# A change to a kernel

A Trainium2 kernel in raw Bass. Each change is traced through the code before it is run; then its result is given, and at the end why.

## The inputs

From the reference program:

~~~python
kernel_name = 'mk_adaln_ffn_d2_seqx_r8_55b6e7'
~~~

The reference program's inputs, by name, type and shape:

~~~text
x: float32 [128, 32, 512]
itok_B_2_6: int32 [128]
itok_B_4_50: int32 [128]
L0_cond_W_gate: float32 [1376, 512]
L0_cond_W_up: float32 [1376, 512]
L0_cond_W_down: float32 [512, 1376]
L0_cond_A_gate: float32 [1, 16, 16, 512]
L0_cond_B_gate: float32 [1, 16, 1376, 16]
L0_cond_A_up: float32 [1, 16, 16, 512]
L0_cond_B_up: float32 [1, 16, 1376, 16]
L0_cond_A_down: float32 [1, 16, 16, 1376]
L0_cond_B_down: float32 [1, 16, 512, 16]
L0_ffn_weight: float32 [512, 512]
L0_ffn_bias: float32 [512]
L1_cond_A: float32 [64, 512, 16]
L1_cond_B: float32 [64, 16, 512]
L1_ffn_lora_A: float32 [8, 16, 512]
L1_ffn_lora_B: float32 [8, 512, 16]
L1_ffn_W: float32 [512, 512]
L1_ffn_bias: float32 [512]
L1_ffn_lora_weights: float32 [8]
~~~

## The kernel

This version passes the check below. Parts that the changes do not touch are left out, as marked.

~~~python
from contextlib import ExitStack
import numpy as np
import concourse.bass as bass
from concourse import mybir
BATCH, SEQ, H = 128, 32, 512
F = 1376
RANK = 16
R0, R1 = 16, 64
N_LORA = 8
P = 128
TOKENS = BATCH * SEQ
G = TOKENS // P
GB = P // SEQ
KC = H // P
CHUNKS = [(1024, 352), (0, 512), (512, 512)]
BLOCKS = [(f, min(P, F - f)) for f in range(0, F, P)]
NBLK = len(BLOCKS)
CHUNK_BLOCKS = [range(8, 11), range(0, 4), range(4, 8)]
NC = len(CHUNKS)
T_AT = CHUNKS[0][1]
RING_LAG = [0, -1, 1]
ACT_SLOT = [0, 1, 0]
ACTT_SLOT = [0, 4, 0]
AW = KC * 2 * RANK
ADW = NBLK * RANK
GR = GB * RANK
GW = F + 2 * GR
GU_BANK = [(0, 1), (2, 0), (1, 2)]
MW = H + GR
MH = MW // 2
# ... lines 31 to 33 left out
ROWS_RING = 3
f32 = mybir.dt.float32
f32r = mybir.dt.float32r
i32 = mybir.dt.int32
ALU = mybir.AluOpType
ACT = mybir.ActivationFunctionType
def constants():
    p = np.arange(P)
    ident = np.eye(P, dtype=np.float32)
    own = (p[:, None] // SEQ == np.arange(GR)[None, :] // RANK) * np.float32(LORA0_SCALE)
    own_tok = np.concatenate([own, own], axis=1).astype(np.float32)
    own_row = (p[:, None] // (2 * RANK) == p[None, :] // SEQ).astype(np.float32)
    idx = np.zeros((P, 11), np.float32)
    for b in range(GB):
        idx[:, b] = RANK * ((p % GR) // RANK == b)
        idx[:, 5 + b] = RANK * (p // (2 * RANK) == b)
    idx[:, 4] = idx[:, 9] = p % RANK
    idx[:, 10] = p
    return np.concatenate([ident, own_tok, own_row, idx], axis=1).astype(np.float32)
CONST_W = 3 * P + 11
def build_adaln_ffn(nc, xT, x, wgu, signT, wd, bd, btab, atab, la, lbT, lw, w1T, a1, b1tab,
                    bias0, bias1, id0, id1, consts, sb_table, c_table, out):
    ctx = ExitStack()
    with ctx:
        base = (nc.sbuf_base + 31) // 32 * 32
        cursor = [base]
        def place(name, shape, dtype, at=None):
            n = 4 * int(np.prod(shape[1:]))
            n = (n + 31) // 32 * 32
            if at is None:
                at = cursor
            t = nc.alloc_sbuf_tensor_at(name, shape, dtype, offset=at[0])
            at[0] += n
            return t
# ... lines 68 to 71 left out
        down_at = [cursor[0]]
        down_sb = place("down_sb", [P, NBLK, 2, MW], f32r)
        down_end = cursor[0]
        xT_raw = place("xT_raw", [P, KC, P], f32)
        xT_sb = place("xT_sb", [P, KC, 2, P], f32r)
        a_raw = place("a_raw", [P, GB, AW + ADW], f32)
        t_own = place("t_own", [P, 2, 2, GR], f32)
        tT_sb = place("tT_sb", [P, 2, 2, P], f32r)
        loop_at = [cursor[0]]
        b_raw = place("b_raw", [P, 1024], f32)
        b_sb = [place(f"b_sb{c}", [P, 2 * w], f32r) for c, (_, w) in enumerate(CHUNKS)]
        b_end = cursor[0]
        x_sb = place("x_sb", [P, H], f32)
        x1T_sb = place("x1T_sb", [P, KC, 2, P], f32r)
        act_sb = place("act_sb", [P, 2, 512], f32)
        actT_sb = place("actT_sb", [P, 8, 2, P], f32r)
        td_own = place("td_own", [P, 2, GR], f32)
# ... lines 89 to 94 left out
        c_sb = place("c_sb", [P, 2, H], f32r)
        b1_raw = place("b1_raw", [P, GB, KC * RANK], f32)
        b1_sb = place("b1_sb", [P, KC, GB, 2, RANK], f32r)
        loop_end = cursor[0]
        bias_sb = place("bias_sb", [P, 2, H], f32)
        const_sb = place("const_sb", [P, CONST_W], f32)
        idx_rows = place("idx_rows", [P, 2, G], i32)
        idx_feat = place("idx_feat", [P, 2, BATCH], i32)
        now = place("now", [P, 2 * GB + 4], i32)
        now_a, now_b1 = now[:, 0:GB], now[:, GB:2 * GB]
        now_b, now_sb, now_c, zero = (now[:, 2 * GB + n:2 * GB + n + 1] for n in range(4))
        assert cursor[0] <= nc.sbuf_usable_end, (cursor[0], nc.sbuf_usable_end)
        ident = const_sb[:, 0:P]
        own_tok = const_sb[:, P:2 * P]
        own_row = const_sb[:, 2 * P:3 * P]
        idx_c = const_sb[:, 3 * P:CONST_W]
        wg_a = wg_sb[:, :, :, F:GW].rearrange("p h k (b r) -> p h b k r", b=GB)
        down_a = down_sb[:, :, :, H:MW].rearrange("p n h (b r) -> p h b n r", b=GB)
        def in_place(name, shape, at):
            whole = nc.alloc_sbuf_tensor_at(name + "_raw", shape, f32, offset=at[0])
            return whole, place(name + "_lo", shape, f32r, at)
# ... lines 116 to 139 left out
        wd_hi = nc.alloc_sbuf_tensor_at("wd_hi", [P, KC, F], f32r, offset=wu_at)
        def bank(name):
            return ctx.enter_context(nc.psum_tensor(name, [P, 512], f32))
        gu_ps = [bank("gu0_ps"), bank("gu1_ps"), bank("gu2_ps")]
        y_ps = [bank("y0_ps"), bank("y1_ps")]
        actT_ps, x1T_ps, mix_ps = bank("actT_ps"), bank("x1T_ps"), bank("mix_ps")
        t1_ps, tdT_ps, tT_ps = mix_ps[:, 0:2 * P], mix_ps[:, 0:P], mix_ps[:, 2 * P:4 * P]
        out_ps = x1T_ps
        ring_ps = [y_ps[0], y_ps[1], actT_ps, x1T_ps]
        def sem(name):
            return ctx.enter_context(nc.semaphore(name))
        names = ("const_in", "bias_in", "id_in", "sign_in", "bd_in", "la_in", "lb_in", "w1_in",
                 "sign_done", "wd_hi", "wd_lo", "bd_hi", "bd_lo", "la_hi", "la_lo", "lb_scaled", "lb_hi", "lb_lo",
                 "ids_done", "dve_step", "down_mm", "down_hi", "down_lo", "sbd_mm", "sbd_out", "weff_mm", "weff_sum",
                 "weff_hi", "weff_lo", "a1_hi", "a1_lo", "c_mm", "c_out", "w_hi", "w_lo", "silu_ready")
        S = {n: sem("pro_" + n) for n in names}
# ... lines 156 to 158 left out
        wu_in = [sem(f"pro_wu_in{k}") for k in range(KC)]
        rows_free = [sem(f"pro_rows_free{k}") for k in range(ROWS_RING)]
        names = ("xT_in", "xT_hi", "xT_lo", "x_in", "x_biased", "gate_mm", "up_mm", "silu_done", "act_done",
                 "act_tr", "actT_hi", "actT_lo", "down_mm", "a_in", "a_hi", "a_lo", "ad_hi", "ad_lo", "t_mm",
                 "t_masked", "t_tr", "tT_hi", "tT_lo", "td_masked", "td_tr", "tdT_hi", "tdT_lo", "y_mm", "x1_done",
                 "x1_tr", "x1T_hi", "x1T_lo", "x1_biased", "b1_in", "b1_hi", "b1_lo", "t1_mm", "t1_added", "t1_masked",
                 "t1_hi", "t1_lo", "c_in", "c_hi", "c_lo", "out_mm", "out_done", "stored", "b_in", "b_hi", "b_lo",
                 "sbd_in", "sbd_hi", "sbd_lo", "idx", "idx_a")
        L = {n: sem(n) for n in names}
        block = ctx.enter_context(nc.Block())
        def after(engine, semaphore, count):
            if not isinstance(count, int) or count > 0:
                engine.wait_ge(semaphore, count)
        def hi(t):
            return t.bitcast(f32)
        def rows_stored(engine):
            for k in range(ROWS_RING):
                engine.wait_ge(rows_free[k], 16 * len(range(k, 10, ROWS_RING)))
        @block.sync
        def _(sp):
# ... lines 179 to 203 left out
            def load_xT(g):
                after(sp, L["xT_lo"], g)
                sp.dma_start(xT_raw[:], xT[bass.ds(g * P, P), :].rearrange("p (k t) -> p k t", k=KC)
                             ).then_inc(L["xT_in"], 16)
            def load_x(g):
                after(sp, L["stored"], 16 * g)
                sp.dma_start(x_sb[:], x[bass.ds(g * P, P), :]).then_inc(L["x_in"], 16)
            def store(g):
                sp.wait_ge(L["out_done"], g + 1)
                sp.dma_start(out[bass.ds(g * P, P), :], x_sb[:]).then_inc(L["stored"], 16)
            load_xT(1)
            sp.wait_ge(S["down_mm"], NBLK)
# ... lines 216 to 223 left out
            store(G - 1)
            sp.wait_ge(L["stored"], 16 * G)
        @block.gpsimd
        def _(pool):
            pool.dma_start(const_sb[:], consts).then_inc(S["const_in"], 16)
            pool.dma_start(id_raw[:, 0, :], id0.to_broadcast([P, BATCH])).then_inc(S["id_in"], 16)
            pool.dma_start(id_raw[:, 1, :], id1.to_broadcast([P, BATCH])).then_inc(S["id_in"], 16)
            nc.gpsimd.memset(zero, 0).then_inc(S["ids_done"], 1)
            pool.wait_ge(S["ids_done"], 5)
            def gather(dst, index, table, signal):
                nc.gpsimd.indirect_dma_start(
                    out=dst, out_offset=None, in_=table,
                    in_offset=bass.IndirectOffsetOnAxis(ap=index, axis=0)).then_inc(signal, 16)
            def gather_a(g):
                after(pool, L["ad_lo"], g)
                nc.gpsimd.tensor_copy(now_a, idx_feat[:, 0, bass.ds(g * GB, GB)]).then_inc(L["idx_a"], 1)
                pool.wait_ge(L["idx_a"], 1)
                pool.sem_clear(L["idx_a"])
                for b in range(GB):
                    gather(a_raw[:, b, :], now_a[:, b:b + 1], atab, L["a_in"])
            def indices(g, prev, nxt):
                n = 0
                if nxt is not None:
                    after(pool, L["b_lo"], nxt * NC)
                    nc.gpsimd.tensor_copy(now_b, idx_rows[:, 0, bass.ds(nxt, 1)]).then_inc(L["idx"], 1)
                    n += 1
                if g is not None:
                    after(pool, L["sbd_lo"], g)
                    nc.gpsimd.tensor_copy(now_sb, idx_rows[:, 0, bass.ds(g, 1)]).then_inc(L["idx"], 1)
                    after(pool, L["b1_lo"], g)
                    nc.gpsimd.tensor_copy(now_b1, idx_feat[:, 1, bass.ds(g * GB, GB)]).then_inc(L["idx"], 1)
                    n += 2
                if prev is not None:
                    after(pool, L["out_mm"], prev)
                    nc.gpsimd.tensor_copy(now_c, idx_rows[:, 1, bass.ds(prev, 1)]).then_inc(L["idx"], 1)
                    n += 1
                pool.wait_ge(L["idx"], n)
                pool.sem_clear(L["idx"])
            def gather_b(g, c):
                if c > 0:
                    pool.wait_ge(L["b_lo"], g * NC + c)
                    nc.gpsimd.tensor_tensor(now_b, now_b, zero, ALU.add).then_inc(L["idx"], 1)
                    pool.wait_ge(L["idx"], 1)
                    pool.sem_clear(L["idx"])
                gather(b_raw[:, 0:2 * CHUNKS[c][1]], now_b, btab[c], L["b_in"])
            def add_bias0(g):
                pool.wait_ge(L["x_in"], 16 * g + 16)
                nc.gpsimd.tensor_tensor(x_sb[:], x_sb[:], bias_sb[:, 0, :], ALU.add).then_inc(L["x_biased"], 1)
            def add_bias1(g):
                pool.wait_ge(L["x1_tr"], g + 1)
                nc.gpsimd.tensor_tensor(x_sb[:], x_sb[:], bias_sb[:, 1, :], ALU.add).then_inc(L["x1_biased"], 1)
            def step(g, prev, nxt):
                indices(g, prev, nxt)
# ... lines 277 to 291 left out
                    add_bias1(prev)
                if nxt is not None:
                    gather_b(nxt, 2)
            gather_a(0)
            pool.dma_start(bias_sb[:, 0, :], bias0.to_broadcast([P, H])).then_inc(S["bias_in"], 16)
            pool.dma_start(bias_sb[:, 1, :], bias1.to_broadcast([P, H])).then_inc(S["bias_in"], 16)
            nc.gpsimd.tensor_copy(now_b, idx_rows[:, 0, 0:1]).then_inc(L["idx"], 1)
            pool.wait_ge(L["idx"], 1)
            pool.sem_clear(L["idx"])
            pool.wait_ge(S["sbd_mm"], 2)
            for c in range(NC):
                gather_b(0, c)
            pool.wait_ge(S["down_mm"], NBLK)
            rows_stored(pool)
            pool.wait_ge(S["bias_in"], 32)
            step(0, None, 1)
            with pool.Fori(1, G - 1) as g:
# ... lines 309 to 312 left out
        def _(act):
            def copy(o, i):
                return nc.scalar.copy(o, i)
            def split_xT(g):
                act.wait_ge(L["xT_in"], 16 * g + 16)
                after(act, L["up_mm"], g * NC)
                copy(xT_sb[:, :, 0, :], xT_raw[:]).then_inc(L["xT_hi"], 1)
            def split_a(g):
                act.wait_ge(L["a_in"], 16 * GB * g + 16 * GB)
                after(act, L["t_mm"], g)
                copy(wg_a[:, 0], a_raw[:, :, 0:AW].rearrange("p b (k r) -> p b k r", k=KC)).then_inc(L["a_hi"], 1)
            def split_ad(g):
                act.wait_ge(L["a_in"], 16 * GB * g + 16 * GB)
                after(act, L["down_mm"], g * NC)
                copy(down_a[:, 0], a_raw[:, :, AW:].rearrange("p b (n r) -> p b n r", n=NBLK)).then_inc(L["ad_hi"], 1)
            def split_b(g, c):
                act.wait_ge(L["b_in"], 16 * (g * NC + c) + 16)
                after(act, L["up_mm"], (g - 1) * NC + c + 1)
                copy(b_sb[c][:], b_raw[:, 0:2 * CHUNKS[c][1]]).then_inc(L["b_hi"], 1)
            def split_sbd(g):
                act.wait_ge(L["sbd_in"], 16 * g + 16)
                after(act, L["y_mm"], g)
                copy(sbd_sb[:], row_raw[:]).then_inc(L["sbd_hi"], 1)
            def split_b1(g):
                act.wait_ge(L["b1_in"], 16 * GB * g + 16 * GB)
                after(act, L["t1_mm"], g)
                copy(b1_sb[:, :, :, 0, :].rearrange("p k b r -> p b k r"),
                     b1_raw[:].rearrange("p b (k r) -> p b k r", k=KC)).then_inc(L["b1_hi"], 1)
            def split_c(g):
                act.wait_ge(L["c_in"], 16 * g + 16)
                copy(c_sb[:, 0, :], c_raw[:]).then_inc(L["c_hi"], 1)
            def silu(g, c):
                w = CHUNKS[c][1]
                act.wait_ge(L["gate_mm"], g * NC + c + 1)
                after(act, L["act_tr"], g * NC + RING_LAG[c])
                nc.scalar.activation(act_sb[:, ACT_SLOT[c], 0:w], gu_ps[GU_BANK[c][0]][:, 0:w], ACT.Silu
                                     ).then_inc(L["silu_done"], 1)
            def split_actT(g, c):
                n = len(CHUNK_BLOCKS[c])
                act.wait_ge(L["act_tr"], g * NC + c + 1)
                after(act, L["down_mm"], g * NC + RING_LAG[c])
                copy(actT_sb[:, ACTT_SLOT[c]:ACTT_SLOT[c] + n, 0, :],
                     actT_ps[:, 0:n * P].rearrange("p (n t) -> p n t", n=n)).then_inc(L["actT_hi"], 1)
            def split_t(g):
                act.wait_ge(L["t_tr"], g + 1)
                after(act, L["up_mm"], g * NC)
                copy(tT_sb[:, 0, :, :], tT_ps.rearrange("p (u t) -> p u t", u=2)).then_inc(L["tT_hi"], 1)
            def split_td(g):
                act.wait_ge(L["td_tr"], g + 1)
                after(act, L["y_mm"], g)
                copy(tdT_sb[:, 0, :], tdT_ps).then_inc(L["tdT_hi"], 1)
            def split_x1(g):
                act.wait_ge(L["x1_tr"], g + 1)
                after(act, L["t1_mm"], g)
                copy(x1T_sb[:, :, 0, :], x1T_ps[:].rearrange("p (k t) -> p k t", k=KC)).then_inc(L["x1T_hi"], 1)
            def split_up(c):
                f, w = CHUNKS[c]
                for k in range(KC):
                    act.wait_ge(wu_in[k], 16)
                    copy(wu_sb[:, 0, k, f:f + w], wu_raw[:, k, f:f + w]).then_inc(S["w_hi"], 1)
            def split_t1(g):
                act.wait_ge(L["t1_masked"], g + 1)
                after(act, L["out_mm"], g)
                copy(t1_sb[:, 0, :], t1_sum[:]).then_inc(L["t1_hi"], 1)
            def step(g, prev, nxt):
                if g is not None:
# ... lines 379 to 411 left out
            def split_a1(n):
                act.wait_ge(a1_in[n // 4], 16)
                after(act, S["c_mm"], n - A1_RING + 1)
                copy(a1_hi[:, n % A1_RING, :, :], a1_raw[:, n, :, :]).then_inc(S["a1_hi"], 1)
            def split_wd(k):
                act.wait_ge(wd_in[k], 16)
                copy(wd_hi[:, k, :], wd_raw[:, k, :]).then_inc(S["wd_hi"], 1)
            def rows_slot(n):
                after(act, rows_free[n % ROWS_RING], 16 * (n // ROWS_RING))
                return rows_out[:, n % ROWS_RING, :]
# ... lines 422 to 444 left out
            for n, (_, m) in enumerate(BLOCKS):
                act.wait_ge(S["down_mm"], n + 1)
                copy(down_sb[0:m, n, 0, 0:H], ring_ps[(KC + 10 + n) % 4][0:m, :]).then_inc(S["down_hi"], 1)
                if n < KC:
                    act.wait_ge(wg_in[n], 16)
                    copy(wg_sb[:, 0, n, 0:F], wg_raw[:, n, 0:F]).then_inc(S["w_hi"], 1)
                if n == 4:
                    split_xT(0)
# ... lines 453 to 455 left out
                if n == 7:
                    act.wait_ge(S["const_in"], 16)
                    nc.scalar.activation(mix_ps[:, 0:1], ident[:, 0:1], ACT.Silu).then_inc(S["silu_ready"], 1)
            split_up(0)
            rows_stored(act)
# ... lines 461 to 470 left out
        def _(dve):
            def lo(o, whole, high):
                return nc.vector.tensor_tensor(o, whole, hi(high), ALU.subtract)
            steps = [0]
            def link(instruction):
                steps[0] += 1
                instruction.then_inc(S["dve_step"], 1)
                dve.wait_ge(S["dve_step"], steps[0])
            def split_xT(g):
                dve.wait_ge(L["xT_hi"], g + 1)
                lo(xT_sb[:, :, 1, :], xT_raw[:], xT_sb[:, :, 0, :]).then_inc(L["xT_lo"], 1)
            def split_a(g):
                dve.wait_ge(L["a_hi"], g + 1)
                lo(wg_a[:, 1], a_raw[:, :, 0:AW].rearrange("p b (k r) -> p b k r", k=KC), wg_a[:, 0]
                   ).then_inc(L["a_lo"], 1)
            def split_ad(g):
                dve.wait_ge(L["ad_hi"], g + 1)
                lo(down_a[:, 1], a_raw[:, :, AW:].rearrange("p b (n r) -> p b n r", n=NBLK), down_a[:, 0]
                   ).then_inc(L["ad_lo"], 1)
            def split_b(g, c):
                dve.wait_ge(L["b_hi"], g * NC + c + 1)
                lo(b_sb[c][GR:, :], b_raw[GR:, 0:2 * CHUNKS[c][1]], b_sb[c][GR:, :]).then_inc(L["b_lo"], 1)
            def split_sbd(g):
                dve.wait_ge(L["sbd_hi"], g + 1)
                lo(sbd_sb[GR:, :], row_raw[GR:, :], sbd_sb[GR:, :]).then_inc(L["sbd_lo"], 1)
            def split_b1(g):
                dve.wait_ge(L["b1_hi"], g + 1)
                lo(b1_sb[:, :, :, 1, :].rearrange("p k b r -> p b k r"),
                   b1_raw[:].rearrange("p b (k r) -> p b k r", k=KC),
                   b1_sb[:, :, :, 0, :].rearrange("p k b r -> p b k r")).then_inc(L["b1_lo"], 1)
            def split_c(g):
                dve.wait_ge(L["c_hi"], g + 1)
                lo(c_sb[:, 1, :], c_raw[:], c_sb[:, 0, :]).then_inc(L["c_lo"], 1)
            def gated(g, c):
                w = CHUNKS[c][1]
                dve.wait_ge(L["up_mm"], g * NC + c + 1)
                dve.wait_ge(L["silu_done"], g * NC + c + 1)
                a = act_sb[:, ACT_SLOT[c], 0:w]
                nc.vector.tensor_tensor(a, a, gu_ps[GU_BANK[c][1]][:, 0:w], ALU.mult).then_inc(L["act_done"], 1)
            def split_actT(g, c):
                n, at = len(CHUNK_BLOCKS[c]), ACTT_SLOT[c]
                dve.wait_ge(L["actT_hi"], g * NC + c + 1)
                lo(actT_sb[:, at:at + n, 1, :], actT_ps[:, 0:n * P].rearrange("p (n t) -> p n t", n=n),
                   actT_sb[:, at:at + n, 0, :]).then_inc(L["actT_lo"], 1)
            def own_t(g):
                dve.wait_ge(L["t_mm"], g + 1)
                after(dve, L["t_tr"], g)
                t = gu_ps[0][:, T_AT:T_AT + 2 * GR].rearrange("p (b u r) -> p u b r", b=GB, u=2)
                for d in range(2):
                    last = nc.vector.tensor_tensor(t_own[:, :, d, :].rearrange("p u (b r) -> p u b r", b=GB), t,
                                                   own_tok.rearrange("p (u b r) -> p u b r", u=2, b=GB), ALU.mult)
                last.then_inc(L["t_masked"], 1)
            def split_t(g):
                dve.wait_ge(L["tT_hi"], g + 1)
                lo(tT_sb[:, 1, :, :], tT_ps.rearrange("p (u t) -> p u t", u=2), tT_sb[:, 0, :, :]
                   ).then_inc(L["tT_lo"], 1)
            def own_td(g):
                dve.wait_ge(L["down_mm"], g * NC + NC)
                after(dve, L["td_tr"], g)
                for d in range(2):
                    last = nc.vector.tensor_tensor(td_own[:, d, :], y_ps[1][:, H - MH:MH], own_tok[:, 0:GR], ALU.mult)
                last.then_inc(L["td_masked"], 1)
            def split_td(g):
                dve.wait_ge(L["tdT_hi"], g + 1)
                lo(tdT_sb[:, 1, :], tdT_ps, tdT_sb[:, 0, :]).then_inc(L["tdT_lo"], 1)
            def add_y(g):
                dve.wait_ge(L["y_mm"], g + 1)
                dve.wait_ge(L["x_biased"], g + 1)
                nc.vector.tensor_tensor(x_sb[:, 0:MH], x_sb[:, 0:MH], y_ps[0][:, 0:MH], ALU.add)
                nc.vector.tensor_tensor(x_sb[:, MH:H], x_sb[:, MH:H], y_ps[1][:, 0:H - MH],
                                        ALU.add).then_inc(L["x1_done"], 1)
            def split_x1(g):
                dve.wait_ge(L["x1T_hi"], g + 1)
                lo(x1T_sb[:, :, 1, :], x1T_ps[:].rearrange("p (k t) -> p k t", k=KC), x1T_sb[:, :, 0, :]
                   ).then_inc(L["x1T_lo"], 1)
            def split_up(c):
                f, w = CHUNKS[c]
                for k in range(KC):
                    dve.wait_ge(S["w_hi"], KC + c * KC + k + 1)
                    lo(wu_sb[:, 1, k, f:f + w], wu_raw[:, k, f:f + w], wu_sb[:, 0, k, f:f + w]
                       ).then_inc(S["w_lo"], 1)
            def own_t1(g):
                dve.wait_ge(L["t1_mm"], g + 1)
                nc.vector.tensor_copy(t1_sum[:], t1_ps[:, 0:P]).then_inc(L["t1_added"], 1)
                dve.wait_ge(L["t1_added"], 2 * g + 1)
                nc.vector.tensor_tensor(t1_sum[:], t1_sum[:], t1_ps[:, P:2 * P], ALU.add).then_inc(L["t1_added"], 1)
                dve.wait_ge(L["t1_added"], 2 * g + 2)
                nc.vector.tensor_tensor(t1_sum[:], t1_sum[:], own_row, ALU.mult).then_inc(L["t1_masked"], 1)
            def split_t1(g):
                dve.wait_ge(L["t1_hi"], g + 1)
                lo(t1_sb[:, 1, :], t1_sum[:], t1_sb[:, 0, :]).then_inc(L["t1_lo"], 1)
            def add_out(g):
                dve.wait_ge(L["out_mm"], g + 1)
                dve.wait_ge(L["x1_biased"], g + 1)
                nc.vector.tensor_tensor(x_sb[:], x_sb[:], out_ps[:], ALU.add).then_inc(L["out_done"], 1)
            def step(g, prev, nxt):
                if g is not None:
# ... lines 568 to 609 left out
            link(nc.vector.tensor_scalar(lw_sb[:, 1:2], lw_sb[:, 0:1], LORA1_SCALE, None, ALU.mult))
            nc.vector.tensor_scalar(lb_raw[:], lb_raw[:], lw_sb[:, 1:2], None, ALU.mult).then_inc(S["lb_scaled"], 1)
            dve.wait_ge(S["la_hi"], 1)
            lo(la_lo[:], la_raw[:], la_hi[:]).then_inc(S["la_lo"], 1)
            dve.wait_ge(S["lb_hi"], 1)
            lo(lb_lo[:], lb_raw[:], lb_hi[:]).then_inc(S["lb_lo"], 1)
            def split_a1(n):
                dve.wait_ge(S["a1_hi"], n + 1)
                lo(a1_lo[:, n, :, :], a1_raw[:, n, :, :], a1_hi[:, n % A1_RING, :, :]).then_inc(S["a1_lo"], 1)
            dve.wait_ge(S["w1_in"], 16)
            for k in range(KC + 1):
# ... lines 621 to 624 left out
                if k > 0:
                    dve.wait_ge(S["weff_hi"], k)
                    lo(weff_lo[:, k - 1, :], weff_raw[:, k - 1, :], weff_hi[:, k - 1, :]).then_inc(S["weff_lo"], 1)
                if k == KC - 1:
                    split_a1(0)
# ... lines 630 to 633 left out
            for n, count in enumerate((R0, R1)):
                link(nc.vector.tensor_scalar(id_f[:, n, :], id_raw[:, n, :], float(count - 1), 0.0, ALU.min, ALU.max))
                nc.vector.tensor_scalar(idx_feat[:, n, :], id_f[:, n, :], float(P), idx_c[:, 10:11],
                                        ALU.mult, ALU.add).then_inc(S["ids_done"], 1)
                own = id_f[:, n, :].rearrange("p (g b) -> p b g", b=GB)
                link(nc.vector.tensor_scalar(id_acc[:, n, :], own[:, 0, :], idx_c[:, 5 * n:5 * n + 1],
                                             idx_c[:, 5 * n + 4:5 * n + 5], ALU.mult, ALU.add))
                for b in range(1, GB):
                    to = idx_rows if b == GB - 1 else id_acc
                    last = nc.vector.scalar_tensor_tensor(to[:, n, :], own[:, b, :], idx_c[:, 5 * n + b:5 * n + b + 1],
                                                          id_acc[:, n, :], ALU.mult, ALU.add)
                    if b < GB - 1:
                        link(last)
                last.then_inc(S["ids_done"], 1)
            for n in range(A1_RING, 8):
                split_a1(n)
            dve.wait_ge(S["bd_hi"], 1)
            lo(bd_lo[:], bd_raw[:], bd_hi[:]).then_inc(S["bd_lo"], 1)
            for k in range(KC):
                dve.wait_ge(S["wd_hi"], k + 1)
                lo(wd_lo[:, k, :], wd_raw[:, k, :], wd_hi[:, k, :]).then_inc(S["wd_lo"], 1)
            for n, (_, m) in enumerate(BLOCKS):
                dve.wait_ge(S["down_hi"], n + 1)
                lo(down_sb[0:m, n, 1, 0:H], ring_ps[(KC + 10 + n) % 4][0:m, :], down_sb[0:m, n, 0, 0:H]
                   ).then_inc(S["down_lo"], 1)
                if n < KC:
                    dve.wait_ge(S["w_hi"], n + 1)
                    lo(wg_sb[:, 1, n, 0:F], wg_raw[:, n, 0:F], wg_sb[:, 0, n, 0:F]).then_inc(S["w_lo"], 1)
                if n == 4:
                    split_xT(0)
# ... lines 664 to 677 left out
        def _(pe):
            def product(o, terms, signal, start=True, stop=True, check=True):
                for n, (w, m) in enumerate(terms):
                    last = nc.tensor.matmul(o, w, m, start=start and n == 0, stop=stop and n == len(terms) - 1,
                                            skip_group_check=not check)
                return last.then_inc(signal, 1) if signal is not None else last
            THREE = ((0, 0), (0, 1), (1, 0))
            def first(g):
                return isinstance(g, int) and g == 0
            def gate(g, c):
                f, w = CHUNKS[c]
                if c == 0:
                    pe.wait_ge(L["xT_lo"], g + 1)
                    pe.wait_ge(L["a_lo"], g + 1)
                    if first(g):
                        pe.wait_ge(S["w_lo"], KC)
                    after(pe, L["act_done"], g * NC - 1)
                    w += 2 * GR
                elif c == 1:
                    after(pe, L["act_done"], g * NC)
                else:
                    pe.wait_ge(L["act_done"], g * NC + 1)
                last = product(gu_ps[GU_BANK[c][0]][:, 0:w], [(xT_sb[:, k, a, :], wg_sb[:, b, k, f:f + w])
                                                             for k in range(KC) for a, b in THREE], None)
                if c == 0:
                    last.then_inc(L["t_mm"], 1)
            def up(g, c):
                f, w = CHUNKS[c]
                if first(g):
                    pe.wait_ge(S["w_lo"], KC + (c + 1) * KC)
                after(pe, L["silu_done"], g * NC + c)
                product(gu_ps[GU_BANK[c][1]][:, 0:w], [(xT_sb[:, k, a, :], wu_sb[:, b, k, f:f + w])
                                                       for k in range(KC) for a, b in THREE], None)
            def lora(g, c, u):
                w = CHUNKS[c][1]
                if c == 0 and u == 0:
                    pe.wait_ge(L["tT_lo"], g + 1)
                if u == 0:
                    pe.wait_ge(L["b_lo"], g * NC + c + 1)
                product(gu_ps[GU_BANK[c][u]][:, 0:w], [(tT_sb[:, a, u, :], b_sb[c][:, u * w:(u + 1) * w])
                                                       for a in range(2)],
                        L[("gate_mm", "up_mm")[u]], start=False, check=False)
            def t_transpose(g):
                if first(g):
                    pe.wait_ge(S["silu_ready"], 1)
                pe.wait_ge(L["t_masked"], g + 1)
                after(pe, L["tT_lo"], g)
                for u in range(2):
                    last = nc.tensor.transpose(tT_ps[:, u * P:(u + 1) * P],
                                               t_own[:, u, :, :].rearrange("p d r -> p (d r)"), ident)
                last.then_inc(L["t_tr"], 1)
            def act_transpose(g, c):
                pe.wait_ge(L["act_done"], g * NC + c + 1)
                after(pe, L["actT_lo"], g * NC + c)
                if first(g) and c == 0:
                    pe.wait_ge(S["down_lo"], NBLK)
                for n, blk in enumerate(CHUNK_BLOCKS[c]):
                    m = BLOCKS[blk][1]
                    last = nc.tensor.transpose(actT_ps[0:m, n * P:(n + 1) * P],
                                               act_sb[:, ACT_SLOT[c], n * P:n * P + m], ident)
                last.then_inc(L["act_tr"], 1)
            def down(g, c):
                pe.wait_ge(L["actT_lo"], g * NC + c + 1)
                if c == 0:
                    pe.wait_ge(L["ad_lo"], g + 1)
                    after(pe, L["x1_done"], g)
                for n, blk in enumerate(CHUNK_BLOCKS[c]):
                    m = BLOCKS[blk][1]
                    for a, b in THREE:
                        for half in range(2):
                            last = nc.tensor.matmul(
                                y_ps[half][:, 0:MH], actT_sb[0:m, ACTT_SLOT[c] + n, a, :],
                                down_sb[0:m, blk, b, half * MH:(half + 1) * MH],
                                start=c == 0 and n == 0 and (a, b) == (0, 0),
                                stop=c == NC - 1 and n == len(CHUNK_BLOCKS[c]) - 1 and (a, b) == (1, 0))
                last.then_inc(L["down_mm"], 1)
            def td_transpose(g):
                pe.wait_ge(L["td_masked"], g + 1)
                after(pe, L["t1_added"], 2 * g)
                nc.tensor.transpose(tdT_ps, td_own[:].rearrange("p d r -> p (d r)"), ident).then_inc(L["td_tr"], 1)
            def down_lora(g):
                pe.wait_ge(L["tdT_lo"], g + 1)
                pe.wait_ge(L["sbd_lo"], g + 1)
                for a in range(2):
                    for half, (c0, c1) in enumerate(((0, MH), (MH, H))):
                        last = nc.tensor.matmul(y_ps[half][:, 0:c1 - c0], tdT_sb[:, a, :], sbd_sb[:, c0:c1],
                                                start=False, stop=a == 1, skip_group_check=True)
                last.then_inc(L["y_mm"], 1)
            def x1_transpose(g):
                pe.wait_ge(L["x1_done"], g + 1)
                after(pe, L["out_done"], g)
                for k in range(KC):
                    last = nc.tensor.transpose(x1T_ps[:, k * P:(k + 1) * P], x_sb[:, k * P:(k + 1) * P], ident)
                last.then_inc(L["x1_tr"], 1)
            def t1_product(g):
                pe.wait_ge(L["x1T_lo"], g + 1)
                pe.wait_ge(L["b1_lo"], g + 1)
                product(t1_ps, [(b1_sb[:, k, :, :, :].rearrange("p b h r -> p (b h r)"),
                                 x1T_sb[:, k, :, :].rearrange("p h t -> p (h t)"))
                                for k in range(KC)], L["t1_mm"])
            def out_product(g):
                pe.wait_ge(L["t1_lo"], g + 1)
                pe.wait_ge(L["c_lo"], g + 1)
                product(out_ps[:], [(t1_sb[:, a, :], c_sb[:, b, :]) for a, b in THREE], L["out_mm"])
            def step(g, prev, nxt):
                if g is not None:
                    gate(g, 0)
                    up(g, 0)
                    t_transpose(g)
                if prev is not None:
                    down(prev, 2)
                if g is not None:
                    lora(g, 0, 0)
                    lora(g, 0, 1)
                    gate(g, 1)
                    lora(g, 1, 0)
                if prev is not None:
                    td_transpose(prev)
                if g is not None:
                    act_transpose(g, 0)
                    up(g, 1)
                    lora(g, 1, 1)
                if prev is not None:
                    down_lora(prev)
                if g is not None:
                    gate(g, 2)
                    lora(g, 2, 0)
                    act_transpose(g, 1)
                if prev is not None:
                    x1_transpose(prev)
                if g is not None:
                    down(g, 0)
                    up(g, 2)
                    lora(g, 2, 1)
                if prev is not None:
                    t1_product(prev)
                if g is not None:
                    down(g, 1)
                    act_transpose(g, 2)
                if prev is not None:
# ... lines 818 to 855 left out
def kernel(**inputs):
# ... lines 857 to 861 left out
    gate_b = v["L0_cond_B_gate"][0].transpose(0, 2, 1).reshape(R0 * RANK, F)
    up_b = v["L0_cond_B_up"][0].transpose(0, 2, 1).reshape(R0 * RANK, F)
# ... lines 864 to 868 left out
    arrays = {
        "xT": x.reshape(G, P, KC, P).transpose(0, 3, 2, 1).reshape(G * P, H),
        "x": x,
        "wgu": np.stack([feat(v["L0_cond_W_gate"].T), feat(v["L0_cond_W_up"].T)], axis=1).reshape(P, 2 * KC, F),
        "signT": feat(v["L0_ffn_weight"].T),
        "wd": feat(v["L0_cond_W_down"]),
        "bd": feat(v["L0_cond_B_down"][0].transpose(1, 0, 2).reshape(H, R0 * RANK)),
        **{f"btab{c}": np.concatenate([gate_b[:, f:f + w], up_b[:, f:f + w]], axis=1)
           for c, (f, w) in enumerate(CHUNKS)},
        "atab": np.concatenate([a_rows, ad_rows], axis=1),
        "la": v["L1_ffn_lora_A"].reshape(N_LORA * RANK, H),
        "lbT": v["L1_ffn_lora_B"].transpose(0, 2, 1).reshape(N_LORA * RANK, H),
        "lw": np.repeat(v["L1_ffn_lora_weights"], RANK).reshape(P, 1),
        "w1T": feat(v["L1_ffn_W"].T),
# ... lines 883 to 892 left out
    args = {n: nc.dram_tensor(f"in_{n}", a.shape, mybir.dt.from_np(a.dtype), kind="ExternalInput").ap()
            for n, a in arrays.items()}
    args["btab"] = [args.pop(f"btab{c}") for c in range(NC)]
    args["sb_table"] = nc.dram_tensor("sb_table", (R0 * RANK, H), f32, kind="Internal").ap()
    args["c_table"] = nc.dram_tensor("c_table", (R1 * RANK, H), f32, kind="Internal").ap()
    args["out"] = nc.dram_tensor("out_x", (TOKENS, H), f32, kind="ExternalOutput").ap()
# ... lines 899 to 902 left out
~~~

## The check

Each version is built for the chip and then run in the instruction-level simulator with its race detector on. The run must end, and the outputs must be finite and agree with the reference within bounds. A version can fail by a data race, a semaphore race, a deadlock, NaN or inf, wrong values, a read of memory that it has not written, or a refusal by the build. The simulator fills memory that was never written with NaN and refuses most reads of bytes that still belong to an earlier tile.

## Change 1, to the kernel above

~~~diff
--- before.py
+++ after.py
@@ -21,6 +21,7 @@
 RING_LAG = [0, -1, 1]
 ACT_SLOT = [0, 1, 0]
 ACTT_SLOT = [0, 4, 0]
+B_SLOT = [0, 1, 0]
 AW = KC * 2 * RANK
 ADW = NBLK * RANK
 GR = GB * RANK
@@ -43,14 +44,15 @@
     own = (p[:, None] // SEQ == np.arange(GR)[None, :] // RANK) * np.float32(LORA0_SCALE)
     own_tok = np.concatenate([own, own], axis=1).astype(np.float32)
     own_row = (p[:, None] // (2 * RANK) == p[None, :] // SEQ).astype(np.float32)
-    idx = np.zeros((P, 11), np.float32)
+    idx = np.zeros((P, 12), np.float32)
     for b in range(GB):
         idx[:, b] = RANK * ((p % GR) // RANK == b)
         idx[:, 5 + b] = RANK * (p // (2 * RANK) == b)
     idx[:, 4] = idx[:, 9] = p % RANK
     idx[:, 10] = p
+    idx[:, 11] = R0 * RANK * (p // GR)
     return np.concatenate([ident, own_tok, own_row, idx], axis=1).astype(np.float32)
-CONST_W = 3 * P + 11
+CONST_W = 3 * P + 12
 def build_adaln_ffn(nc, xT, x, wgu, signT, wd, bd, btab, atab, la, lbT, lw, w1T, a1, b1tab,
                     bias0, bias1, id0, id1, consts, sb_table, c_table, out):
     ctx = ExitStack()
@@ -75,11 +77,11 @@
         xT_raw = place("xT_raw", [P, KC, P], f32)
         xT_sb = place("xT_sb", [P, KC, 2, P], f32r)
         a_raw = place("a_raw", [P, GB, AW + ADW], f32)
-        t_own = place("t_own", [P, 2, 2, GR], f32)
-        tT_sb = place("tT_sb", [P, 2, 2, P], f32r)
+        t_own = place("t_own", [P, 2, GR], f32)
+        tT_sb = place("tT_sb", [P, 2, P], f32r)
         loop_at = [cursor[0]]
-        b_raw = place("b_raw", [P, 1024], f32)
-        b_sb = [place(f"b_sb{c}", [P, 2 * w], f32r) for c, (_, w) in enumerate(CHUNKS)]
+        b_raw = place("b_raw", [P, 2, 512], f32)
+        b_sb = [place(f"b_sb{c}", [P, 2, w], f32r) for c, (_, w) in enumerate(CHUNKS)]
         b_end = cursor[0]
         x_sb = place("x_sb", [P, H], f32)
         x1T_sb = place("x1T_sb", [P, KC, 2, P], f32r)
@@ -98,11 +100,11 @@
         loop_end = cursor[0]
         bias_sb = place("bias_sb", [P, 2, H], f32)
         const_sb = place("const_sb", [P, CONST_W], f32)
-        idx_rows = place("idx_rows", [P, 2, G], i32)
+        idx_rows = place("idx_rows", [P, 3, G], i32)
         idx_feat = place("idx_feat", [P, 2, BATCH], i32)
-        now = place("now", [P, 2 * GB + 4], i32)
+        now = place("now", [P, 2 * GB + 5], i32)
         now_a, now_b1 = now[:, 0:GB], now[:, GB:2 * GB]
-        now_b, now_sb, now_c, zero = (now[:, 2 * GB + n:2 * GB + n + 1] for n in range(4))
+        now_b, now_sb, now_c, zero, now_b2 = (now[:, 2 * GB + n:2 * GB + n + 1] for n in range(5))
         assert cursor[0] <= nc.sbuf_usable_end, (cursor[0], nc.sbuf_usable_end)
         ident = const_sb[:, 0:P]
         own_tok = const_sb[:, P:2 * P]
@@ -143,7 +145,7 @@
         gu_ps = [bank("gu0_ps"), bank("gu1_ps"), bank("gu2_ps")]
         y_ps = [bank("y0_ps"), bank("y1_ps")]
         actT_ps, x1T_ps, mix_ps = bank("actT_ps"), bank("x1T_ps"), bank("mix_ps")
-        t1_ps, tdT_ps, tT_ps = mix_ps[:, 0:2 * P], mix_ps[:, 0:P], mix_ps[:, 2 * P:4 * P]
+        t1_ps, tdT_ps, tT_ps = mix_ps[:, 0:2 * P], mix_ps[:, 0:P], mix_ps[:, 2 * P:3 * P]
         out_ps = x1T_ps
         ring_ps = [y_ps[0], y_ps[1], actT_ps, x1T_ps]
         def sem(name):
@@ -162,7 +164,7 @@
                  "act_tr", "actT_hi", "actT_lo", "down_mm", "a_in", "a_hi", "a_lo", "ad_hi", "ad_lo", "t_mm",
                  "t_masked", "t_tr", "tT_hi", "tT_lo", "td_masked", "td_tr", "tdT_hi", "tdT_lo", "y_mm", "x1_done",
                  "x1_tr", "x1T_hi", "x1T_lo", "x1_biased", "b1_in", "b1_hi", "b1_lo", "t1_mm", "t1_added", "t1_masked",
-                 "t1_hi", "t1_lo", "c_in", "c_hi", "c_lo", "out_mm", "out_done", "stored", "b_in", "b_hi", "b_lo",
+                 "t1_hi", "t1_lo", "c_in", "c_hi", "c_lo", "out_mm", "out_done", "stored", "b_in0", "b_in1", "b_hi", "b_lo",
                  "sbd_in", "sbd_hi", "sbd_lo", "idx", "idx_a")
         L = {n: sem(n) for n in names}
         block = ctx.enter_context(nc.Block())
@@ -229,7 +231,7 @@
             pool.dma_start(id_raw[:, 0, :], id0.to_broadcast([P, BATCH])).then_inc(S["id_in"], 16)
             pool.dma_start(id_raw[:, 1, :], id1.to_broadcast([P, BATCH])).then_inc(S["id_in"], 16)
             nc.gpsimd.memset(zero, 0).then_inc(S["ids_done"], 1)
-            pool.wait_ge(S["ids_done"], 5)
+            pool.wait_ge(S["ids_done"], 6)
             def gather(dst, index, table, signal):
                 nc.gpsimd.indirect_dma_start(
                     out=dst, out_offset=None, in_=table,
@@ -245,7 +247,7 @@
                 n = 0
                 if nxt is not None:
                     after(pool, L["b_lo"], nxt * NC)
-                    nc.gpsimd.tensor_copy(now_b, idx_rows[:, 0, bass.ds(nxt, 1)]).then_inc(L["idx"], 1)
+                    nc.gpsimd.tensor_copy(now_b, idx_rows[:, 2, bass.ds(nxt, 1)]).then_inc(L["idx"], 1)
                     n += 1
                 if g is not None:
                     after(pool, L["sbd_lo"], g)
@@ -260,12 +262,12 @@
                 pool.wait_ge(L["idx"], n)
                 pool.sem_clear(L["idx"])
             def gather_b(g, c):
-                if c > 0:
-                    pool.wait_ge(L["b_lo"], g * NC + c)
-                    nc.gpsimd.tensor_tensor(now_b, now_b, zero, ALU.add).then_inc(L["idx"], 1)
+                if c == 2:
+                    pool.wait_ge(L["b_lo"], g * NC + 1)
+                    nc.gpsimd.tensor_tensor(now_b2, now_b, zero, ALU.add).then_inc(L["idx"], 1)
                     pool.wait_ge(L["idx"], 1)
                     pool.sem_clear(L["idx"])
-                gather(b_raw[:, 0:2 * CHUNKS[c][1]], now_b, btab[c], L["b_in"])
+                gather(b_raw[:, B_SLOT[c], 0:CHUNKS[c][1]], now_b2 if c == 2 else now_b, btab[c], L[f"b_in{B_SLOT[c]}"])
             def add_bias0(g):
                 pool.wait_ge(L["x_in"], 16 * g + 16)
                 nc.gpsimd.tensor_tensor(x_sb[:], x_sb[:], bias_sb[:, 0, :], ALU.add).then_inc(L["x_biased"], 1)
@@ -295,7 +297,7 @@
             gather_a(0)
             pool.dma_start(bias_sb[:, 0, :], bias0.to_broadcast([P, H])).then_inc(S["bias_in"], 16)
             pool.dma_start(bias_sb[:, 1, :], bias1.to_broadcast([P, H])).then_inc(S["bias_in"], 16)
-            nc.gpsimd.tensor_copy(now_b, idx_rows[:, 0, 0:1]).then_inc(L["idx"], 1)
+            nc.gpsimd.tensor_copy(now_b, idx_rows[:, 2, 0:1]).then_inc(L["idx"], 1)
             pool.wait_ge(L["idx"], 1)
             pool.sem_clear(L["idx"])
             pool.wait_ge(S["sbd_mm"], 2)
@@ -326,9 +328,12 @@
                 after(act, L["down_mm"], g * NC)
                 copy(down_a[:, 0], a_raw[:, :, AW:].rearrange("p b (n r) -> p b n r", n=NBLK)).then_inc(L["ad_hi"], 1)
             def split_b(g, c):
-                act.wait_ge(L["b_in"], 16 * (g * NC + c) + 16)
+                if c == 1:
+                    act.wait_ge(L["b_in1"], 16 * g + 16)
+                else:
+                    act.wait_ge(L["b_in0"], 32 * g + (16 if c == 0 else 32))
                 after(act, L["up_mm"], (g - 1) * NC + c + 1)
-                copy(b_sb[c][:], b_raw[:, 0:2 * CHUNKS[c][1]]).then_inc(L["b_hi"], 1)
+                copy(b_sb[c][:, 0, :], b_raw[:, B_SLOT[c], 0:CHUNKS[c][1]]).then_inc(L["b_hi"], 1)
             def split_sbd(g):
                 act.wait_ge(L["sbd_in"], 16 * g + 16)
                 after(act, L["y_mm"], g)
@@ -356,7 +361,7 @@
             def split_t(g):
                 act.wait_ge(L["t_tr"], g + 1)
                 after(act, L["up_mm"], g * NC)
-                copy(tT_sb[:, 0, :, :], tT_ps.rearrange("p (u t) -> p u t", u=2)).then_inc(L["tT_hi"], 1)
+                copy(tT_sb[:, 0, :], tT_ps).then_inc(L["tT_hi"], 1)
             def split_td(g):
                 act.wait_ge(L["td_tr"], g + 1)
                 after(act, L["y_mm"], g)
@@ -489,7 +494,7 @@
                    ).then_inc(L["ad_lo"], 1)
             def split_b(g, c):
                 dve.wait_ge(L["b_hi"], g * NC + c + 1)
-                lo(b_sb[c][GR:, :], b_raw[GR:, 0:2 * CHUNKS[c][1]], b_sb[c][GR:, :]).then_inc(L["b_lo"], 1)
+                lo(b_sb[c][:, 1, :], b_raw[:, B_SLOT[c], 0:CHUNKS[c][1]], b_sb[c][:, 0, :]).then_inc(L["b_lo"], 1)
             def split_sbd(g):
                 dve.wait_ge(L["sbd_hi"], g + 1)
                 lo(sbd_sb[GR:, :], row_raw[GR:, :], sbd_sb[GR:, :]).then_inc(L["sbd_lo"], 1)
@@ -516,14 +521,12 @@
                 dve.wait_ge(L["t_mm"], g + 1)
                 after(dve, L["t_tr"], g)
                 t = gu_ps[0][:, T_AT:T_AT + 2 * GR].rearrange("p (b u r) -> p u b r", b=GB, u=2)
-                for d in range(2):
-                    last = nc.vector.tensor_tensor(t_own[:, :, d, :].rearrange("p u (b r) -> p u b r", b=GB), t,
-                                                   own_tok.rearrange("p (u b r) -> p u b r", u=2, b=GB), ALU.mult)
-                last.then_inc(L["t_masked"], 1)
+                nc.vector.tensor_tensor(t_own[:].rearrange("p u (b r) -> p u b r", b=GB), t,
+                                        own_tok.rearrange("p (u b r) -> p u b r", u=2, b=GB), ALU.mult
+                                        ).then_inc(L["t_masked"], 1)
             def split_t(g):
                 dve.wait_ge(L["tT_hi"], g + 1)
-                lo(tT_sb[:, 1, :, :], tT_ps.rearrange("p (u t) -> p u t", u=2), tT_sb[:, 0, :, :]
-                   ).then_inc(L["tT_lo"], 1)
+                lo(tT_sb[:, 1, :], tT_ps, tT_sb[:, 0, :]).then_inc(L["tT_lo"], 1)
             def own_td(g):
                 dve.wait_ge(L["down_mm"], g * NC + NC)
                 after(dve, L["td_tr"], g)
@@ -645,6 +648,9 @@
                     if b < GB - 1:
                         link(last)
                 last.then_inc(S["ids_done"], 1)
+            dve.wait_ge(S["ids_done"], 5)
+            nc.vector.tensor_scalar(idx_rows[:, 2, :], idx_rows[:, 0, :], 1.0, idx_c[:, 11:12], ALU.mult, ALU.add
+                                    ).then_inc(S["ids_done"], 1)
             for n in range(A1_RING, 8):
                 split_a1(n)
             dve.wait_ge(S["bd_hi"], 1)
@@ -708,24 +714,24 @@
                 after(pe, L["silu_done"], g * NC + c)
                 product(gu_ps[GU_BANK[c][1]][:, 0:w], [(xT_sb[:, k, a, :], wu_sb[:, b, k, f:f + w])
                                                        for k in range(KC) for a, b in THREE], None)
-            def lora(g, c, u):
+            def lora(g, c):
                 w = CHUNKS[c][1]
-                if c == 0 and u == 0:
+                if c == 0:
                     pe.wait_ge(L["tT_lo"], g + 1)
-                if u == 0:
-                    pe.wait_ge(L["b_lo"], g * NC + c + 1)
-                product(gu_ps[GU_BANK[c][u]][:, 0:w], [(tT_sb[:, a, u, :], b_sb[c][:, u * w:(u + 1) * w])
-                                                       for a in range(2)],
-                        L[("gate_mm", "up_mm")[u]], start=False, check=False)
+                pe.wait_ge(L["b_lo"], g * NC + c + 1)
+                for n, (a, b) in enumerate(THREE):
+                    for u, done in ((0, "gate_mm"), (1, "up_mm")):
+                        rows = slice(u * GR, (u + 1) * GR)
+                        last = nc.tensor.matmul(gu_ps[GU_BANK[c][u]][:, 0:w], tT_sb[rows, a, :], b_sb[c][rows, b, :],
+                                                start=False, stop=n == 2, skip_group_check=True)
+                        if n == 2:
+                            last.then_inc(L[done], 1)
             def t_transpose(g):
                 if first(g):
                     pe.wait_ge(S["silu_ready"], 1)
                 pe.wait_ge(L["t_masked"], g + 1)
                 after(pe, L["tT_lo"], g)
-                for u in range(2):
-                    last = nc.tensor.transpose(tT_ps[:, u * P:(u + 1) * P],
-                                               t_own[:, u, :, :].rearrange("p d r -> p (d r)"), ident)
-                last.then_inc(L["t_tr"], 1)
+                nc.tensor.transpose(tT_ps, t_own[:].rearrange("p u r -> p (u r)"), ident).then_inc(L["t_tr"], 1)
             def act_transpose(g, c):
                 pe.wait_ge(L["act_done"], g * NC + c + 1)
                 after(pe, L["actT_lo"], g * NC + c)
@@ -787,28 +793,25 @@
                 if prev is not None:
                     down(prev, 2)
                 if g is not None:
-                    lora(g, 0, 0)
-                    lora(g, 0, 1)
+                    lora(g, 0)
                     gate(g, 1)
-                    lora(g, 1, 0)
                 if prev is not None:
                     td_transpose(prev)
                 if g is not None:
                     act_transpose(g, 0)
                     up(g, 1)
-                    lora(g, 1, 1)
+                    lora(g, 1)
                 if prev is not None:
                     down_lora(prev)
                 if g is not None:
                     gate(g, 2)
-                    lora(g, 2, 0)
                     act_transpose(g, 1)
                 if prev is not None:
                     x1_transpose(prev)
                 if g is not None:
                     down(g, 0)
                     up(g, 2)
-                    lora(g, 2, 1)
+                    lora(g, 2)
                 if prev is not None:
                     t1_product(prev)
                 if g is not None:
@@ -873,7 +876,7 @@
         "signT": feat(v["L0_ffn_weight"].T),
         "wd": feat(v["L0_cond_W_down"]),
         "bd": feat(v["L0_cond_B_down"][0].transpose(1, 0, 2).reshape(H, R0 * RANK)),
-        **{f"btab{c}": np.concatenate([gate_b[:, f:f + w], up_b[:, f:f + w]], axis=1)
+        **{f"btab{c}": np.concatenate([gate_b[:, f:f + w], up_b[:, f:f + w]], axis=0)
            for c, (f, w) in enumerate(CHUNKS)},
         "atab": np.concatenate([a_rows, ad_rows], axis=1),
         "la": v["L1_ffn_lora_A"].reshape(N_LORA * RANK, H),
~~~

### Trace

1. The hunks, in order.
 - `B_SLOT = [0, 1, 0]`.
 - The constant table grows to 12 index columns; column 11 is `R0 * RANK * (p // GR)`.
 - `t_own` becomes [P,2,64] and `tT_sb` [P,2,P]. `b_raw` becomes [P,2,512] and `b_sb[c]` [P,2,w].
 - `idx_rows` gets a third row, and `now` gets `now_b2`.
 - `tT_ps` shrinks to columns 256:384 of `mix_ps`.
 - `b_in` becomes `b_in0` and `b_in1`.
 - Pool waits for `ids_done` 6. `indices` and the prologue read row 2. `gather_b` uses slots.
 - ACT: `split_b` and `split_t`. DVE: `split_b`, `own_t`, `split_t` and the new index instruction.
 - PE: `lora` does both halves with K=64, there is one transpose, and `step` is reordered.
 - `btab` is concatenated on axis 0.

2. Are the gathered rows right? Row 0 of `idx_rows` holds 16*id + p%16, with the id picked by `(p % GR) // RANK`. Column 11 adds 0 for p<64 and 256 for p>=64. `gate_b` has 16*16 = 256 rows, so the stacked table has 512 rows of width w. Id 15 on p=127 gives 240+15+256 = 511, the last row. Partitions 0-63 get gate rows and 64-127 get up rows.

3. Is the index ready? Increments of `ids_done` are the memset (1), then for n=0 `idx_feat` and the last row op, then the same for n=1: total 5. `dve.wait_ge(S["ids_done"], 5)` needs all five, so row 0 has completed, which also covers the same-engine read-after-write that the Trainium skill's VectorE page warns of. The new op makes 6, and Pool waits for 6. Could DVE wait forever on the memset? Pool issues it after three `dma_start` calls with no wait. The operand form (immediate, then a [P,1] scalar) matches the `idx_feat` line, and the values stay far below 2^24.

4. Space. `t_own` 1024 to 512 bytes, `tT_sb` 2048 to 1024, `idx_rows` 256 to 384. `now` is 13*4 = 52, padded to 64 as before. The constants are 1584 padded to 1600, as before. `b_raw` stays 4096 and each `b_sb` keeps its size. The total falls. The prologue overlays sit in left-out lines, but the sizes from `loop_at` to `loop_end` do not change.

5. First trip of `gather_b`. Chunk 0 writes `b_raw` slot 0, bytes 0..1407; chunk 1 writes slot 1, bytes 2048..4095, now without waiting for `b_lo` 1. Is that memory still used by the prologue? Pool passes `pool.wait_ge(S["sbd_mm"], 2)` first, which already guarded bytes 0..2815. The owner of bytes 2816..4095 is in left-out lines and cannot be confirmed; nothing printed puts a later reader there.

6. Chunk 2 waits `b_lo` >= g*3+1, so slot 0 has been read by both ACT (`b_hi` precedes `b_lo`) and DVE. `now_b2` is separate, so the chunk 1 gather in flight still reads an unchanged `now_b`. The next `indices` waits for `b_lo` nxt*3: with nxt=1 it is 3, so all gathers of group 0 have landed before `now_b` changes. With nxt=31 it is 93. The old `now_b2` reader is covered by the same count.

7. Can the semaphores mix? `b_in0` for g=0: chunk 0 brings 16, and chunk 2 brings 32 but is issued only after ACT passed the wait for 16. For g=1 the waits are 48 and 64, and chunk 0 is issued after `b_lo` 3. `b_in1` takes 16 per group: 16, 32, ..., 512. The Trainium skill's DMA page warns about two DMAs in flight on one semaphore; chunks 0 and 1 fly together but on different ones. That is sound.

8. `b_sb[c]`: ACT writes plane 0 after `up_mm` (g-1)*3+c+1. That increment is on the last u=1 matmul, behind the u=0 ones, and matmuls complete in program order. DVE writes plane 1 after `b_hi`. PE reads after `b_lo` g*3+c+1. Every plane is written before it is read, on all 128 partitions.

9. `t`: `t_own` as `p (u r)` is 128 wide, and the transpose puts gate on rows 0-63 and up on 64-127, the same layout as `b_sb`. `THREE` gives hi*hi, hi*lo and lo*hi; only lo*lo is dropped, as in `gate` and `up`. `tT_lo` still guards `tT_ps`, and `t_tr` guards `t_own`. `tT_sb` is refilled after `up_mm` g*3.

10. Are the K=64 matmuls legal? Both operands start at partition 0 or at 64. They are different row tiles, and the Trainium skill's PSUM page says that two row tiles may not write one bank at once. Pairs: c=0 writes banks 0/1, c=1 writes 2/0, c=2 writes 1/2. Consecutive u=0 and u=1 always differ in bank, and each bank is always hit by the same row tile. Could u=0 of n+1 run beside u=1 of n? That is also two banks. The preceding `up` or `t_transpose` has K=128 and takes all rows. There is no clash.

11. Accumulation: `start=False` onto bits set by `gate` and `up`. Between `gate(g,1)` (bank 2) and its lora come `td_transpose(prev)` (mix bank), `act_transpose(g,0)` (actT bank) and `up(g,1)` (bank 0), so bank 2's bits survive. Between `gate(g,2)` (bank 1) and `lora(g,2)` come actT, x1T, y and bank 2 writes. Bank 1 is untouched.

12. Reuse of banks with the later signals. `up(g,1)` on bank 0 waits `silu_done` g*3+1, and `t` there was read before `tT_lo`. `gate(g,2)` on bank 1 waits `act_done` g*3+1. `up(g,2)` on bank 2 waits `silu_done` g*3+2. After the first two matmuls with n==2, ACT may read the gate bank while the u=1 matmul writes the other bank.

13. Does the later `gate_mm` make a cycle? `gate_mm` g*3+2 now follows `td_transpose(prev)`, `act_transpose(g,0)` and `up(g,1)`. These need `td_masked`, `act_done` g*3+1, `actT_lo` g*3 and `silu_done` g*3+1. `down(prev,2)` already needed that `actT_lo` before `lora(g,0)`, and the rest come from `gated(g,0)` and `silu(g,0)`. `gate_mm` g*3+3 now follows `act_transpose(g,1)`, `x1_transpose(prev)`, `down(g,0)` and `up(g,2)`. These need `actT_lo` g*3+1, `act_done` g*3+2, `x1_done` g, `ad_lo` g+1 and `silu_done` g*3+2. A hang would follow if ACT placed `silu(g,2)` before `split_actT(g,0)` or `split_ad(g)`. The ACT and DVE `step` bodies are left out, so that order is not checked; the printed lines show no cycle. For g=0 `prev` is None, and the chain is shorter.

14. Forecast: no fault is found on the printed lines. The riskiest new access is the chunk 2 gather into slot 0 beside chunk 1 in flight, closed by `pool.wait_ge(L["b_lo"], g * NC + 1)` and the split `b_in0`/`b_in1`. What remains is a hang through the unseen ACT or DVE order, or an overlay under slot 1 in the prologue. The version is expected to pass.

Verdict before the run: it passes the check (chance of passing: 80 in 100).

### Result

The version passed the check. It also gave the right result on a Trainium2 chip.

## Why change 1 passed

A near version failed with a data race:

~~~text
RaceCondition: Single-core race (core 0)
WRITE(now_78) without proper synchronization with prior op READ(now_78) that updates b_in1 to 16, but this WRITE only waited on b_in1 >= 0.
Prior Instruction I-235 :  PL DMACopy out=[dt.float32@b_raw_57_set+512:[[1024, 128], [1, 512]]] in=[dt.float32@in_btab1_set:[[512, 512], [1, 512]], dt.int32@now_78_set+8:[[12, 128], [1, 1]], R[Pool_last_index_233]] queue=qPoolDynamic mode=Copy oob_is_err=True cce_op=AluOpType.bypass single_packet=False ant_dge_precooked=False  update:S[b_in1]+=16
[cut]
~~~

From that version to this one:

~~~diff
--- before.py
+++ after.py
@@ -103,7 +103,7 @@
         idx_rows = place("idx_rows", [P, 3, G], i32)
         idx_feat = place("idx_feat", [P, 2, BATCH], i32)
-        now = place("now", [P, 2 * GB + 4], i32)
+        now = place("now", [P, 2 * GB + 5], i32)
         now_a, now_b1 = now[:, 0:GB], now[:, GB:2 * GB]
-        now_b, now_sb, now_c, zero = (now[:, 2 * GB + n:2 * GB + n + 1] for n in range(4))
+        now_b, now_sb, now_c, zero, now_b2 = (now[:, 2 * GB + n:2 * GB + n + 1] for n in range(5))
         assert cursor[0] <= nc.sbuf_usable_end, (cursor[0], nc.sbuf_usable_end)
         ident = const_sb[:, 0:P]
@@ -265,8 +265,8 @@
                 if c == 2:
                     pool.wait_ge(L["b_lo"], g * NC + 1)
-                    nc.gpsimd.tensor_tensor(now_b, now_b, zero, ALU.add).then_inc(L["idx"], 1)
+                    nc.gpsimd.tensor_tensor(now_b2, now_b, zero, ALU.add).then_inc(L["idx"], 1)
                     pool.wait_ge(L["idx"], 1)
                     pool.sem_clear(L["idx"])
-                gather(b_raw[:, B_SLOT[c], 0:CHUNKS[c][1]], now_b, btab[c], L[f"b_in{B_SLOT[c]}"])
+                gather(b_raw[:, B_SLOT[c], 0:CHUNKS[c][1]], now_b2 if c == 2 else now_b, btab[c], L[f"b_in{B_SLOT[c]}"])
             def add_bias0(g):
                 pool.wait_ge(L["x_in"], 16 * g + 16)
~~~

The change lets the gathers of chunks 0 and 1 be in flight together, because `gather_b` now waits only for `c == 2`. The easiest place to break is the index column those gathers read. Before chunk 2, Pool waits for `b_lo >= g * NC + 1`. That shows chunk 0 landed and was split, but says nothing of chunk 1, whose gather may still be reading `now_b`.

The near version wrote `now_b` there. Its message names the pair's first half: I-235, a gather from `in_btab1_set` reading `now_78_set+8` (column 2*GB = 8, `now_b`) and updating `b_in1` to 16, while the WRITE "only waited on b_in1 >= 0". The writer's line is cut from the message, but the next write to `now_b` after that gather in Pool's program is `nc.gpsimd.tensor_tensor(now_b, now_b, zero, ALU.add)`, and the repair moves only that write.

Here that instruction writes `now_b2`, column 12, and only reads `now_b`. The old reader of `now_b2`, chunk 2's gather of the previous group, is covered by the same count: `b_lo` at 3g+1 implies its data landed. `now_b` itself changes only after `after(pool, L["b_lo"], nxt * NC)`. The deciding rule, that a write must be ordered after a DMA's read of the index through its completion, comes from the message; the Trainium skill's DMA page says the full semaphore increment is what shows a DMA has landed.

The trace in hindsight. The forecast was right; step 6 decided it, with `now_b2` and the `nxt*3` wait.
 False words: 
 - Step 10, "each bank is always hit by the same row tile": bank 0 takes rows 0-63 at c=0 and 64-127 at c=1; PE's waits in between order them, here `up(g,1)` waiting for `silu_done` g*3+1, which comes behind `gate_mm` g*3+1.
 - Step 10, "The preceding `up` or `t_transpose`": with `prev` set, `down(prev, 2)` precedes `lora(g, 0)`, also K=128.
 - Step 12, "After the first two matmuls with n==2": only two exist, and `gate_mm` rises on the first.
 - Step 13, "the rest come from `gated(g,0)` and `silu(g,0)`": `td_masked` comes from `own_td(prev)`. The lists of needs there are also incomplete: `td_transpose(prev)` waits for `t1_added` 2*prev, and `x1_transpose(prev)` waits for `out_done` prev.
 Steps 5 and 13 rested on left-out lines; the pass settles both doubts, the prologue overlay and the hang.

To carry over. When a change lets one more indirect gather stay in flight, check which wait covers the index column it reads, as well as its destination buffer, before the next write to that column.
